# A change to a kernel

A Trainium2 kernel in raw Bass. Each change is traced through the code before it is run; then its result is given, and at the end why.

## The inputs

From the reference program:

~~~python
kernel_name = 'mk_decoder_preln_d1_seqx_r8_0c2698'
~~~

The reference program's inputs, by name, type and shape:

~~~text
x: float32 [4, 512, 128]
ctx_1024: float32 [4, 154, 128]
L0_attn_W_in: float32 [128, 512]
L0_attn_conv_w: float32 [256, 4]
L0_attn_conv_b: float32 [256]
L0_attn_W_xproj: float32 [256, 96]
L0_attn_W_dt: float32 [64, 256]
L0_attn_b_dt: float32 [256]
L0_attn_A_log: float32 [256, 16]
L0_attn_Dp: float32 [256]
L0_attn_W_out: float32 [256, 128]
L0_xattn_Wq1: float32 [16, 128, 8]
L0_xattn_bq1: float32 [16, 8]
L0_xattn_Wk1: float32 [16, 128, 8]
L0_xattn_bk1: float32 [16, 8]
L0_xattn_Wv1: float32 [16, 128, 8]
L0_xattn_bv1: float32 [16, 8]
L0_xattn_Wo1: float32 [128, 128]
L0_xattn_bo1: float32 [128]
L0_xattn_Wq2: float32 [16, 128, 8]
L0_xattn_bq2: float32 [16, 8]
L0_xattn_Wk2: float32 [16, 128, 8]
L0_xattn_bk2: float32 [16, 8]
L0_xattn_Wv2: float32 [16, 128, 8]
L0_xattn_bv2: float32 [16, 8]
L0_xattn_Wo2: float32 [128, 128]
L0_xattn_bo2: float32 [128]
L0_ffn_Wr: float32 [128, 8]
L0_ffn_br: float32 [8]
L0_ffn_W1: float32 [8, 128, 512]
L0_ffn_b1: float32 [8, 512]
L0_ffn_W2: float32 [8, 512, 128]
L0_ffn_b2: float32 [8, 128]
~~~

## The kernel

This version passes the check below. Parts that the changes do not touch are left out, as marked.

~~~python
from contextlib import ExitStack
import concourse.bass as bass
from concourse import mybir
FP32 = mybir.dt.float32
BF16 = mybir.dt.bfloat16
ALU = mybir.AluOpType
ACT = mybir.ActivationFunctionType
AX = mybir.AxisListType
P = 128
B, L, D = 4, 512, 128
T = L // P
DI, DT = 256, 2
RING = 3
N = 16
RANK = 64
CONV = 4
H, HD = 16, 8
SK, SKP = 154, 160
TAIL = SKP - P
PARTS = 3
PROD = PARTS * PARTS * HD
AUG = 96
KAUG = AUG + PARTS
GH = 4
E, FF = 8, 512
FC = FF // P
FIRST, REST = 9, 51
POOL_ONCE, DVE_ONCE = 33, 8
M_STAT, M_XN, M_CONV, M_BC, M_DT, M_YZ = 9, 13, 21, 26, 29, 33
A_STAT, A_XN, A_V1, A_NM, A_V2 = 9, 13, 17, (21, 34), 30
A_OUT = 39
F_STAT, F_XN, F_LOGITS, F_WT, F_ACC = 9, 13, 16, 23, 24
QK_BANK = (6, 5)
SCALE = float(HD) ** -0.5
NEG = -3.0e38
EPS = 1e-5
SNAP = 16
H1_RING = FC + 2
PT_HEADS = 6
CAUSAL = sum((L - P * j) for j in range(T))
PT_AT = [0, 512, 1024, 896]
PT_UNITS = [(0, 512, [0]), (512, 512, [1, 3]), (1024, 256, [2])]
class Batch:
    def __init__(self, turn, lead):
        self.turn, self.lead = turn, lead
        self.index = turn + lead
        self.first = isinstance(turn, int) and turn + lead == 0
class Signal:
    def __init__(self, nc, ctx, name, per_batch):
        self.name, self.per_batch = name, per_batch
        self.sem = ctx.enter_context(nc.semaphore(name))
        self.seen = 0
        self.here = 0
    def start(self):
        self.here = 0
    def at(self, b, k):
        return b.turn * self.per_batch + (b.lead * self.per_batch + k)
    def by(self, instruction, amount=1):
        instruction.then_inc(self.sem, amount)
        self.seen += amount
        self.here += amount
    def settle(self, engine, b, but=0):
        engine.wait_ge(self.sem, self.at(b, self.here - but))
def merge(*chains):
    placed = []
    for lead, chain in chains:
        total, at = sum(w for *_, w in chain), 0.0
        for name, k, w in chain:
            placed.append(((at + w / 2) / total, lead, name, k))
            at += w
    return [(lead, name, k) for _, lead, name, k in sorted(placed, key=lambda step: step[0])]
def decoder_kernel(nc, x, ctx_tokens, W_in, conv_w, conv_b, W_xproj, W_dt, b_dt, A_log, Dp, W_out,
                   Wq1, bq1, Wk1, bk1, Wv1, bv1, Wo1, bo1, Wq2, bq2, Wk2, bk2, Wv2, bv2, Wo2, bo2,
                   Wr, br, W1, b1, W2, b2, q_scratch, k_scratch, out):
    ctx = ExitStack()
    with ctx:
        def sb(name, shape, dt=FP32):
            return ctx.enter_context(nc.sbuf_tensor(name, shape, dt))
        signals = []
        def sig(name, per_batch):
            signals.append(Signal(nc, ctx, name, per_batch))
            return signals[-1]
        def once(name):
            return ctx.enter_context(nc.semaphore(name))
        w_in = sb("w_in", [P, 2 * DI])
        w_xp = sb("w_xp", [P, DT, AUG])
        w_bc = sb("w_bc", [P, DT, PARTS, 2 * N])
        w_dt = sb("w_dt", [AUG, DI])
        w_out = sb("w_out", [P, DT, D])
        cw = sb("cw", [P, DT, CONV])
        cb = sb("cb", [P, DT])
        bdt = sb("bdt", [P, DT])
        a_neg = sb("a_neg", [P, DT, N])
        a_log = sb("a_log", [P, DT, N])
        dp = sb("dp", [P, DT])
        wq, wk, wv, wo = ([sb(f"w{c}{i}", [P, D]) for i in (1, 2)] for c in "qkvo")
        bq, bk, bocol = ([sb(f"b{c}{i}", [P, 1]) for i in (1, 2)] for c in ("q", "k", "oc"))
        bvrow = [sb(f"bv{i}r", [P, D]) for i in (1, 2)]
        bo2row = sb("bo2r", [P, D])
        wr = sb("wr", [P, E])
        brrow = sb("brr", [P, E])
        w1 = sb("w1", [P, E, FF])
        w2 = sb("w2", [P, E, FC, D])
        b1c = sb("b1c", [P, E, FC])
        b2r = sb("b2r", [E, D])
        ident = sb("ident", [P, P])
        identb = sb("identb", [P, P], BF16)
        mask_q = sb("mask_q", [P, P], BF16)
        mask_k = sb("mask_k", [P, P], BF16)
        select = sb("select", [AUG, 2 * N], BF16)
        eps = sb("eps", [P, 1])
        prefer = sb("prefer", [P, E])
        x_tok = sb("x_tok", [P, T, D])
        mst = sb("mst", [P, T, 6])
        mmv = sb("mmv", [P, T, 2])
        mrs = sb("mrs", [P, T])
        xin = sb("xin", [P, DT, CONV - 1 + L])
        conv = sb("conv", [P, DT, L])
        sz = sb("sz", [P, DT, L])
        mxn = sz[:, 0, :].rearrange("p (t d) -> p t d", t=T)
        xc = sb("xc", [P, DT, L])
        bcs = sb("bcs", [AUG, L], BF16)
        bcm = sb("bcm", [AUG, L], BF16)
        spa = conv
        dts = sb("dts", [P, DT, L])
        u = sb("u", [P, DT, L])
        mxnT = u[:, 0, :]
        dA = sb("dA", [P, 2, DT, L])
        st = sb("st", [P, RING, DT, L])
        xdbl = st[0:AUG, RING - 1, 0, :]
        bcr = st[0:AUG, RING - 1, 1, :]
        ysum = yz = conv
        x1 = sb("x1", [P, T, D])
        ast = sb("ast", [P, T, 6])
        amv = sb("amv", [P, T, 2])
        ars = sb("ars", [P, T])
        axn = sb("axn", [P, T, D])
        axnT = sb("axnT", [P, L])
        ctok = sb("ctok", [P, 2, D])
        ctxT = sb("ctxT", [P, P])
        ctx4 = sb("ctx4", [P, GH, TAIL])
        ot = sb("ot", [P, GH, L])
        qp = ot[:, 0:3, :].bitcast(BF16).rearrange("p a (b t) -> p (a b) t", t=L).rearrange("p (i j) t -> p i j t", i=2)
        q_stack = sb("q_stack", [P, H, L], BF16)
        k_stack = sb("k_stack", [P, H, L], BF16)
        k2_stack = sb("k2_stack", [P, H, SKP], BF16)
        v1a = sb("v1a", [P, T, H, 32])
        v2a = sb("v2a", [P, H, 32])
        v2b = sb("v2b", [P, H, 32])
        negm = sb("negm", [P, T, H])
        nmr = sb("nmr", [P, T, H])
        nmp = sb("nmp", [P, T, PARTS, H], BF16)
        nmT = sb("nmT", [PARTS * H, L], BF16)
        pt = sb("pt", [P, PT_HEADS * CAUSAL])
        pth = pt[:, :].rearrange("p (s c) -> p s c", s=PT_HEADS)
        qf = pt[:, 0:2 * L].rearrange("p (i t) -> p i t", i=2)
        qr = pt[:, 2 * L:4 * L].rearrange("p (i t) -> p i t", i=2)
        orc = sb("orc", [P, T, H])
        otok = axn
        oT = axn[:, :, :].rearrange("p t d -> p (t d)")
        hT = axnT
        x2 = x1
        lg = sb("lg", [P, T, E])
        lmx = sb("lmx", [P, T])
        lex = sb("lex", [P, T, E])
        lsm = sb("lsm", [P, T])
        gate = sb("gate", [P, T])
        oneh = sb("oneh", [P, T, E])
        wte = sb("wte", [P, T, E])
        acc = sb("acc", [P, T, D])
        fst = sb("fst", [P, T, 6])
        fmv = sb("fmv", [P, T, 2])
        frs = sb("frs", [P, T])
        h1 = sb("h1", [P, H1_RING, L])
        fxn = h1[:, H1_RING - 1, :].rearrange("p (t d) -> p t d", t=T)
        fxnT = sb("fxnT", [P, L])
        wteT = h1[0:E, H1_RING - 1, :]
        def cross(g, n):
            at = ((GH + 1) * (g % 2) + n) * L
            return pt[:, at:at + L]
        ps = ctx.enter_context(nc.psum_tensor("ps", [P, 8, 512], FP32))
        loaded = once("loaded")
        loaded_rest = once("loaded_rest")
        pool_once = once("pool_once")
        dve_once = once("dve_once")
        act_once = once("act_once")
        turned = once("turned")
        SELF_MAX = []
        for i in range(T):
            per_bank = L // (P * (i + 1))
            SELF_MAX += [(i, h0, per_bank) for h0 in range(0, H, per_bank)]
        CROSS_MAX = [(i, h0, min(3, H - h0)) for i in range(T) for h0 in range(0, H, 3)]
        x_in = sig("x_in", 16)
        m_dve = sig("m_dve", M_YZ)
        m_rstd = sig("m_rstd", 2)
        m_xnt_ps = sig("m_xnt_ps", 1)
        m_xnt = sig("m_xnt", 1)
        m_xz = sig("m_xz", 4)
        m_xin = sig("m_xin", 2)
        m_silu = sig("m_silu", 2)
        m_xp_ps = sig("m_xp_ps", 2)
        m_xdbl = sig("m_xdbl", 1)
        m_dt_ps = sig("m_dt_ps", 2)
        m_soft = sig("m_soft", 4)
        b_bc = sig("b_bc", N)
        c_bc = sig("c_bc", N)
        decay = sig("decay", N)
        driven = sig("driven", N)
        scanned = sig("scanned", 2 * N)
        weighed = sig("weighed", N)
        summed = sig("summed", N)
        m_out_ps = sig("m_out_ps", 1)
        m_x1 = sig("m_x1", 1)
        ctx_in = sig("ctx_in", 32)
        a_dve = sig("a_dve", A_OUT)
        f_dve = sig("f_dve", F_ACC)
        a_x2 = sig("a_x2", 1)
        a_rstd = sig("a_rstd", 2)
        a_xnt_ps = sig("a_xnt_ps", 1)
        a_xnt = sig("a_xnt", 1)
        qk_ps = sig("qk_ps", 4)
        v_ps = sig("v_ps", 2)
        qk_act = sig("qk_act", 12)
        qk_parts = sig("qk_parts", 8)
        spilled = sig("spilled", 64)
        stacked = sig("stacked", 256)
        s_max_ps = sig("s_max_ps", len(SELF_MAX) + len(CROSS_MAX))
        s_max = sig("s_max", len(SELF_MAX) + len(CROSS_MAX))
        nm_ps = sig("nm_ps", 2)
        nm_sb = sig("nm_sb", 2)
        nm_in = sig("nm_in", 96)
        sc_ps = sig("sc_ps", 3 * H + 5 * H // GH)
        probs = sig("probs", 3 * H + 5 * H // GH)
        pv_ps = sig("pv_ps", 2 * H // GH)
        pv_sb = sig("pv_sb", 2 * H // GH)
        ot_ps = sig("ot_ps", 2 * T)
        o_tok = sig("o_tok", 2 * T)
        oT_ps = sig("oT_ps", 2)
        oT_sb = sig("oT_sb", 2)
        hT_ps = sig("hT_ps", 1)
        hT_sb = sig("hT_sb", 1)
        ct_ps = sig("ct_ps", 1)
        ct_sb = sig("ct_sb", 2)
        o2_ps = sig("o2_ps", 1)
        f_rstd = sig("f_rstd", 2)
        f_xnt_ps = sig("f_xnt_ps", 1)
        f_xnt = sig("f_xnt", 1)
        lg_ps = sig("lg_ps", 1)
        lg_exp = sig("lg_exp", 1)
        wt_ps = sig("wt_ps", 1)
        wt_sb = sig("wt_sb", 1)
        b2_ps = sig("b2_ps", 1)
        h1_ps = sig("h1_ps", E * FC)
        h1_act = sig("h1_act", E * FC)
        ye_ps = sig("ye_ps", E)
        ye_acc = sig("ye_acc", E)
        acc_free = sig("acc_free", 16)
        MAMBA = [("m_norm", 0, 5), ("m_norm2", 0, 4), ("m_in", 0, 5), ("m_conv", 0, 7), ("m_proj", 0, 8), ("m_soft", 0, 8)]
        for n in range(N):
            MAMBA += [("scan", n, 2)] + [("drive", n + 1, 2)] * (n + 1 < N) + [("weigh", n, 2)]
        MAMBA += [("m_out", 0, 4), ("m_out2", 0, 4)]
        ATTEND = [("a_norm", 0, 4), ("a_norm2", 0, 3), ("qkv", 0, 6), ("stack", 0, 12)]
        ATTEND += [("smax", g, 0.8) for g in range(len(SELF_MAX))] + [("negm", 0, 8)]
        ATTEND += [("exp", r, 0.8) for r in range(3 * H)] + [("pv", H // GH - 1, 4)]
        ATTEND += [("o_norm", 0, 4), ("q2", 0, 6), ("stack", 1, 12)]
        ATTEND += [("cmax", g, 0.8) for g in range(len(CROSS_MAX))] + [("negm", 1, 8)]
        ATTEND += [("cexp", r, 1) for r in range((GH + 1) * H // GH)] + [("cpv", H // GH - 1, 3)]
        ATTEND += [("o_norm", 1, 5), ("o_out", 0, 3)]
        FEED = [("f_norm", 0, 1), ("f_norm2", 0, 3), ("f_logits", 0, 3), ("up", 0, 2), ("f_logits2", 0, 3), ("up", 1, 2),
                ("f_route", 0, 4), ("up", 2, 2), ("f_bias", 0, 3), ("up", 3, 2)]
        for e in range(1, E + 1):
            for f in range(FC):
                FEED += [("up", FC * e + f, 1.5)] * (e < E)
                if f < 2:
                    FEED += [("down", T * (e - 1) + 2 * f, 1.5), ("down", T * (e - 1) + 2 * f + 1, 1.5)]
        FEED += [("store", 0, 1)]
        STEPS = merge((2, MAMBA), (1, ATTEND), (0, FEED))
        def walk(engine, steps, ahead=None):
            def turn(t, leads, copy=None):
                mine = [step for step in STEPS if step[0] in leads and step[1] in steps]
                for n, (lead, name, k) in enumerate(mine):
                    if n % SNAP == 0 and not isinstance(t, int) and not ahead:
                        engine.reg_mov(copy, t)
                        t = engine.snap(copy)
                    steps[name](Batch(t, lead), k)
            turn(-2, (2,))
            turn(-1, (2, 1))
            with engine.register("turn") as copy, engine.Fori(0, B - 2) as t:
                if ahead:
                    ahead(t)
                turn(t, (2, 1, 0), copy)
            turn(B - 2, (1, 0))
            turn(B - 1, (0,))
        ctx.enter_context(nc.allow_non_contiguous_dma(reason="biases go to partitions once"))
        block = ctx.enter_context(nc.Block())
        @block.sync
        def _(sp):
            first = [
                (w_in[:, :], W_in), (w_xp[:, :, :], W_xproj.rearrange("(d p) e -> p d e", p=P)),
                (w_dt[0:RANK, :], W_dt), (w_out[:, :, :], W_out.rearrange("(d p) e -> p d e", p=P)),
                (cw[:, :, :], conv_w.rearrange("(d p) k -> p d k", p=P)),
                (cb[:, :], conv_b.rearrange("(d p) -> p d", p=P)),
                (bdt[:, :], b_dt.rearrange("(d p) -> p d", p=P)),
                (a_log[:, :, :], A_log.rearrange("(d p) n -> p d n", p=P)),
                (dp[:, :], Dp.rearrange("(d p) -> p d", p=P)),
            ]
            rest = []
            for i, (q, k, v, o) in enumerate([(Wq1, Wk1, Wv1, Wo1), (Wq2, Wk2, Wv2, Wo2)]):
                for to, w in ((acc[:, 2 * i, :], q), (acc[:, 2 * i + 1, :], k), (wv[i][:, :], v)):
                    rest.append((to.rearrange("d (h e) -> d h e", h=H), w.rearrange("h d e -> d h e")))
                rest.append((wo[i][:, :], o))
            for i, (q, k, v, o) in enumerate([(bq1, bk1, bv1, bo1), (bq2, bk2, bv2, bo2)]):
                for e in range(HD):
                    rest.append((bq[i][e * H:(e + 1) * H, :], q[:, e:e + 1]))
                    rest.append((bk[i][e * H:(e + 1) * H, :], k[:, e:e + 1]))
                rest.append((bvrow[i][:, :], v.rearrange("h e -> (h e)").partition_broadcast(P)))
                rest.append((bocol[i][:, :], o.rearrange("(e o) -> e o", o=1)))
            rest += [
                (bo2row[:, :], bo2.partition_broadcast(P)), (wr[:, :], Wr), (brrow[:, :], br.partition_broadcast(P)),
                (w1[:, :, :], W1.rearrange("e h f -> h e f")),
                (w2[:, :, :, :], W2.rearrange("e (c p) h -> p e c h", p=P)),
                (b1c[:, :, :], b1.rearrange("e (c p) -> p e c", p=P)), (b2r[:, :], b2),
            ]
            assert len(first) == FIRST and len(rest) == REST
            def m_norm(b, _):
                if not b.first:
                    sp.wait_ge(a_dve.sem, a_dve.at(b, T + 1 - a_dve.per_batch))
                x_in.by(sp.dma_start(x_tok[:, :, :], x[b.index].rearrange("(t p) d -> p t d", p=P)), 16)
                if b.first:
                    for to, src in rest:
                        sp.dma_start(to, src).then_inc(loaded_rest, 16)
            def a_norm(b, _):
                sp.wait_ge(ct_ps.sem, ct_ps.at(b, 0))
                ctx_in.by(sp.dma_start(ctok[:, 0, :], ctx_tokens[b.index, 0:P, :]), 16)
                ctx_in.by(sp.dma_start(ctok[0:SK - P, 1, :], ctx_tokens[b.index, P:SK, :]), 16)
            def stack(b, a):
                width, ks = ((L, k_stack), (SK, k2_stack))[a]
                q_of = q_scratch.rearrange("j (e h) t -> (j e) h t", h=H)
                k_of = k_scratch.rearrange("j (e h) t -> (j e) h t", h=H)[:, :, 0:width]
                sp.wait_ge(qk_parts.sem, qk_parts.at(b, 4 * a + 3))
                spilled.by(sp.dma_start(q_scratch.rearrange("j r t -> r j t"), qp[:, 0, :, :]), 16)
                sp.wait_ge(qk_parts.sem, qk_parts.at(b, 4 * a + 4))
                spilled.by(sp.dma_start(k_scratch[:, :, 0:width].rearrange("j r t -> r j t"), qp[:, 1, :, 0:width]), 16)
                sp.wait_ge(sc_ps.sem, sc_ps.at(b, 3 * H * a))
                sp.wait_ge(spilled.sem, spilled.at(b, 32 * a + 32))
                rows = PARTS * HD
                for rep in range(PARTS):
                    at, turn, cut = rep * rows, rep * HD, (PARTS - rep) * HD
                    stacked.by(sp.dma_start(q_stack[at:at + rows, :, :], q_of), 16)
                    stacked.by(sp.dma_start(ks[at:at + cut, :, 0:width], k_of[turn:rows]), 16)
                    if rep:
                        stacked.by(sp.dma_start(ks[at + cut:at + rows, :, 0:width], k_of[0:turn]), 16)
                sp.wait_ge(stacked.sem, stacked.at(b, 128 * (a + 1)))
            def negm_rows(b, a):
                sp.wait_ge(nm_sb.sem, nm_sb.at(b, a + 1))
                for j in range(PARTS):
                    nm_in.by(sp.dma_start(q_stack[AUG + j:AUG + j + 1, :, :], nmT[j * H:(j + 1) * H, :]), 16)
            def store(b, _):
                sp.wait_ge(ye_acc.sem, ye_acc.at(b, E))
                acc_free.by(sp.dma_start(out[b.index].rearrange("(t p) d -> p t d", p=P), acc[:, :, :]), 16)
            def ahead(t):
                m, a, f = Batch(t, 2), Batch(t, 1), Batch(t, 0)
                values = [x[m.index].offset, out[f.index].offset, ctx_tokens[a.index, 0:P, :].offset, ctx_tokens[a.index, P:SK, :].offset]
                values = [v * 4 for v in values]
                values += [a_dve.at(m, T + 1 - a_dve.per_batch), ct_ps.at(a, 0), ye_acc.at(f, E)]
                for i in range(2):
                    values += [qk_parts.at(a, 4 * i + 3), qk_parts.at(a, 4 * i + 4), sc_ps.at(a, 3 * H * i), spilled.at(a, 32 * i + 32),
                               stacked.at(a, 128 * (i + 1)), nm_sb.at(a, i + 1)]
                for v in values:
                    sp.lower_val(v)
            for to, src in first:
                sp.dma_start(to, src).then_inc(loaded, 16)
            walk(sp, {"m_norm": m_norm, "a_norm": a_norm, "stack": stack, "negm": negm_rows, "store": store}, ahead)
            sp.wait_ge(acc_free.sem, acc_free.at(Batch(B, 0), 16))
        @block.gpsimd
        def _(pool):
            pool.memset(ident[:, :], 0.0).then_inc(pool_once, 1)
            pool.memset(mask_q[:, :], 0.0).then_inc(pool_once, 1)
            pool.memset(mask_k[:, :], 0.0).then_inc(pool_once, 1)
            pool.memset(select[:, :], 0.0).then_inc(pool_once, 1)
            pool.wait_ge(pool_once, 4)
            pool.affine_select(out=ident[:, :], in_=ident[:, :], compare_op=ALU.not_equal, fill=1.0,
                               base=0, pattern=[[-1, P]], channel_multiplier=1).then_inc(pool_once, 1)
            pool.affine_select(out=mask_q[:, :], in_=mask_q[:, :], compare_op=ALU.is_ge, fill=NEG,
                               base=0, pattern=[[-1, P]], channel_multiplier=1).then_inc(pool_once, 1)
            pool.affine_select(out=mask_k[:, :], in_=mask_k[:, :], compare_op=ALU.is_ge, fill=NEG,
                               base=0, pattern=[[1, P]], channel_multiplier=-1).then_inc(pool_once, 1)
            for j in range(PARTS):
                pool.affine_select(out=select[:, :], in_=select[:, :], compare_op=ALU.not_equal, fill=1.0,
                                   base=-2 * N * j, pattern=[[-1, 2 * N]], channel_multiplier=1).then_inc(pool_once, 1)
                pool.wait_ge(pool_once, 8 + j)
            for e in range(E):
                pool.memset(prefer[:, e:e + 1], float(E - e)).then_inc(pool_once, 1)
            for view in (v1a, v2a, v2b, q_stack, k_stack, k2_stack):
                pool.memset(view[(slice(None),) * len(view.shape)], 0.0).then_inc(pool_once, 1)
            pool.memset(ctx4[:, :, :], 0.0).then_inc(pool_once, 1)
            pool.wait_ge(pool_once, 25)
            ones = [v1a[:, :, :, HD:HD + 1], v2a[:, :, HD:HD + 1]]
            ones += [v2b[32 * c:32 * c + SK - P, :, :].rearrange("p (g c) x -> p g c x", c=GH)[:, :, c, HD:HD + 1] for c in range(GH)]
            ones += [k_stack[AUG:P, :, :], k2_stack[AUG:P, :, 0:SK]]
            for n, view in enumerate(ones):
                pool.memset(view, 1.0).then_inc(pool_once, 1)
                pool.wait_ge(pool_once, 26 + n)
            pool.wait_ge(loaded_rest, REST * 16)
            for i, to in enumerate((wq[0], wk[0], wq[1], wk[1])):
                if i == 3:
                    pool.wait_ge(turned, 3)
                copy = pool.tensor_copy(to[:, :].rearrange("d (e h) -> d h e", h=H),
                                        acc[:, i, :].rearrange("d (h e) -> d h e", h=H))
                copy.then_inc(*((turned, 1) if i < 3 else (acc_free.sem, 16)))
            def split(b, a):
                width = (L, SK)[a]
                for i, w in ((0, L), (1, width)):
                    pool.wait_ge(qk_act.sem, qk_act.at(b, 6 * a + 2 * i + 2))
                    pool.wait_ge(qk_parts.sem, qk_parts.at(b, 4 * a))
                    qk_parts.by(pool.tensor_tensor(qr[:, i, 0:w], qf[:, i, 0:w], qp[:, i, 0, 0:w], ALU.subtract))
                for i, w in ((0, L), (1, width)):
                    pool.wait_ge(qk_act.sem, qk_act.at(b, 6 * a + 5 + i))
                    qk_parts.by(pool.tensor_tensor(qp[:, i, 2, 0:w], qr[:, i, 0:w], qp[:, i, 1, 0:w], ALU.subtract))
            def add_state(b, n):
                if n == 0:
                    summed.start()
                else:
                    pool.wait_ge(weighed.sem, weighed.at(b, n + 1))
                    summed.settle(pool, b)
                    summed.by(pool.tensor_tensor(ysum[:, :, :], st[:, 0, :, :] if n == 1 else ysum[:, :, :],
                                                 st[:, n % RING, :, :], ALU.add), 2 if n == 1 else 1)
            walk(pool, {"weigh": add_state, "qkv": lambda b, _: split(b, 0), "q2": lambda b, _: split(b, 1)})
        @block.scalar
        def _(act):
            act.wait_ge(loaded, FIRST * 16)
            nc.scalar.activation(a_neg[:, :, :], a_log[:, :, :], ACT.Exp).then_inc(act_once, 1)
            nc.scalar.preload_act_table_set("natural_log_exp_and_others")
            act.wait_ge(dve_once, DVE_ONCE)
            act.wait_ge(pool_once, POOL_ONCE)
            def rstd(b, sig, mv, rs, have, at):
                act.wait_ge(have.sem, have.at(b, at))
                sig.by(nc.scalar.activation(rs[:, :], mv[:, :, 1], ACT.Ln, bias=eps[:, 0:1]))
                act.wait_ge(sig.sem, sig.at(b, 1))
                sig.by(nc.scalar.activation(rs[:, :], rs[:, :], ACT.Exp, scale=-0.5))
            def m_norm(b, _):
                rstd(b, m_rstd, mmv, mrs, m_dve, M_STAT)
            def m_in(b, _):
                act.wait_ge(m_xnt_ps.sem, m_xnt_ps.at(b, 1))
                m_xnt.by(nc.scalar.copy(mxnT[:, :], ps[:, 2, :]))
                for d in range(DT):
                    act.wait_ge(m_xz.sem, m_xz.at(b, d + 1))
                    m_xin.by(nc.scalar.copy(xin[:, d, CONV - 1:], ps[:, 2 + d, :]))
            def m_conv(b, _):
                act.wait_ge(m_xz.sem, m_xz.at(b, 4))
                act.wait_ge(m_dve.sem, m_dve.at(b, 0))
                m_silu.by(nc.scalar.activation(sz[:, :, :], ps[:, 2:4, :], ACT.Silu))
                act.wait_ge(m_dve.sem, m_dve.at(b, M_CONV))
                m_silu.by(nc.scalar.activation(xc[:, :, :], conv[:, :, :], ACT.Silu))
                nc.scalar.preload_act_table_set("natural_log_exp_and_others")
            def m_proj(b, _):
                act.wait_ge(m_xp_ps.sem, m_xp_ps.at(b, 1))
                m_xdbl.by(nc.scalar.copy(xdbl[:, :], ps[0:AUG, 2, :]))
            def m_softplus(b, _):
                for d in range(DT):
                    act.wait_ge(m_dt_ps.sem, m_dt_ps.at(b, d + 1))
                    m_soft.by(nc.scalar.activation(spa[:, d, :], ps[:, 2 + d, :], ACT.Abs, bias=bdt[:, d:d + 1]))
                act.wait_ge(m_soft.sem, m_soft.at(b, 2))
                m_soft.by(nc.scalar.activation(spa[:, :, :], spa[:, :, :], ACT.Exp, scale=-1.0))
                act.wait_ge(m_soft.sem, m_soft.at(b, 3))
                m_soft.by(nc.scalar.activation(spa[:, :, :], spa[:, :, :], ACT.Ln, bias=1.0))
            def scan(b, n):
                if n == 0:
                    act.wait_ge(m_dve.sem, m_dve.at(b, M_DT))
                act.wait_ge(scanned.sem, scanned.at(b, max(DT * (n - 1), 0)))
                for d in range(DT):
                    last = nc.scalar.activation(dA[:, n % 2, d, 1:], dts[:, d, 1:], ACT.Exp, scale=a_neg[:, d, n:n + 1])
                decay.by(last)
            def a_norm(b, _):
                rstd(b, a_rstd, amv, ars, a_dve, A_STAT)
            def qkv(b, _):
                act.wait_ge(a_xnt_ps.sem, a_xnt_ps.at(b, 1))
                a_xnt.by(nc.scalar.copy(axnT[:, :], ps[:, 4, :]))
                act.wait_ge(ct_ps.sem, ct_ps.at(b, 1))
                ct_sb.by(nc.scalar.copy(ctxT[:, :], ps[:, 5, 0:P]))
                ct_sb.by(nc.scalar.copy(ctx4[:, :, 0:SK - P], ps[:, 5, P:SK].unsqueeze(1).to_broadcast([P, GH, SK - P])))
                split(b, 0)
            def split(b, a):
                width = (L, SK)[a]
                if a == 0:
                    act.wait_ge(loaded_rest, REST * 16)
                for i, (w, bias) in enumerate(((L, bq[a]), (width, bk[a]))):
                    act.wait_ge(qk_ps.sem, qk_ps.at(b, 2 * a + i + 1))
                    act.wait_ge(qk_parts.sem, qk_parts.at(b, 4 * a))
                    qk_act.by(nc.scalar.activation(qf[:, i, 0:w], ps[:, QK_BANK[i], 0:w], ACT.Identity, bias=bias[:, 0:1]))
                    act.wait_ge(spilled.sem, spilled.at(b, 32 * a))
                    qk_act.by(nc.scalar.activation(qp[:, i, 0, 0:w], ps[:, QK_BANK[i], 0:w], ACT.Identity, bias=bias[:, 0:1]))
                for i, w in enumerate((L, width)):
                    act.wait_ge(qk_parts.sem, qk_parts.at(b, 4 * a + i + 1))
                    qk_act.by(nc.scalar.copy(qp[:, i, 1, 0:w], qr[:, i, 0:w]))
            def negm_rows(b, a):
                act.wait_ge(nm_ps.sem, nm_ps.at(b, a + 1))
                act.wait_ge(nm_in.sem, nm_in.at(b, 48 * a))
                nm_sb.by(nc.scalar.copy(nmT[:, :], ps[0:PARTS * H, 4, :]))
            def exp(b, r):
                h, (at, w, _) = r // 3, PT_UNITS[r % 3]
                act.wait_ge(pv_ps.sem, pv_ps.at(b, (h - PT_HEADS) // GH + 1 if h >= PT_HEADS else 0))
                act.wait_ge(sc_ps.sem, sc_ps.at(b, r + 1))
                probs.by(nc.scalar.activation(pth[:, h % PT_HEADS, at:at + w], ps[:, 4 + r % 2, 0:w], ACT.Exp, scale=SCALE))
            def cexp(b, m):
                g, r = m // (GH + 1), 3 * H + m
                act.wait_ge(pv_ps.sem, pv_ps.at(b, H // GH + g - 1))
                act.wait_ge(sc_ps.sem, sc_ps.at(b, r + 1))
                probs.by(nc.scalar.activation(cross(g, m % (GH + 1)), ps[:, 4 + r % 2, :], ACT.Exp, scale=SCALE))
            def o_norm(b, a):
                act.wait_ge(oT_ps.sem, oT_ps.at(b, a + 1))
                oT_sb.by(nc.scalar.copy(oT[:, :], ps[:, 4, :]))
            def q2(b, _):
                act.wait_ge(hT_ps.sem, hT_ps.at(b, 1))
                hT_sb.by(nc.scalar.activation(hT[:, :], ps[:, 5, :], ACT.Identity, bias=bocol[0][:, 0:1]))
                split(b, 1)
            def f_norm(b, _):
                rstd(b, f_rstd, fmv, frs, f_dve, F_STAT)
            def f_logits(b, _):
                act.wait_ge(f_xnt_ps.sem, f_xnt_ps.at(b, 1))
                f_xnt.by(nc.scalar.copy(fxnT[:, :], ps[:, 7, :]))
            def f_logits2(b, _):
                act.wait_ge(f_dve.sem, f_dve.at(b, F_LOGITS))
                lg_exp.by(nc.scalar.activation(lex[:, :, :], lg[:, :, :], ACT.Exp))
            def f_route(b, _):
                act.wait_ge(wt_ps.sem, wt_ps.at(b, 1))
                wt_sb.by(nc.scalar.copy(wteT[:, :], ps[0:E, 7, :]))
            def up(b, c):
                if c >= H1_RING:
                    act.wait_ge(ye_ps.sem, ye_ps.at(b, (c - H1_RING) // FC + 1))
                act.wait_ge(h1_ps.sem, h1_ps.at(b, c + 1))
                h1_act.by(nc.scalar.activation(h1[:, c % H1_RING, :], ps[:, c % 2, :], ACT.Relu,
                                               bias=b1c[:, c // FC, c % FC:c % FC + 1]))
            walk(act, {"m_norm": m_norm, "m_in": m_in, "m_conv": m_conv, "m_proj": m_proj, "m_soft": m_softplus, "scan": scan,
                  "a_norm": a_norm, "qkv": qkv, "negm": negm_rows, "exp": exp, "o_norm": o_norm,
                  "q2": q2, "cexp": cexp, "f_norm": f_norm, "f_logits": f_logits, "f_logits2": f_logits2, "f_route": f_route,
                  "up": up})
        @block.vector
        def _(dve):
# ... lines 540 to 550 left out
            def norm_stats(b, sig, src, st, mv, between):
                for t in range(T):
                    sig.by(nc.vector.bn_stats(st[:, t, :], src[:, t, :]))
                sig.settle(dve, b)
                sig.by(between())
                for t in range(T):
                    sig.by(nc.vector.bn_aggr(mv[:, t, :], st[:, t, :]))
                sig.settle(dve, b)
            def norm_scale(b, sig, have, src, mv, rs, to):
                dve.wait_ge(have.sem, have.at(b, 2))
                for t in range(T):
                    sig.by(nc.vector.tensor_scalar(to[:, t, :], src[:, t, :], mv[:, t, 0:1], rs[:, t:t + 1],
                                                   ALU.subtract, ALU.mult))
            def m_norm(b, _):
                m_dve.start()
                dve.wait_ge(x_in.sem, x_in.at(b, 16))
                norm_stats(b, m_dve, x_tok, mst, mmv,
                           lambda: nc.vector.memset(xin[:, :, 0:CONV - 1], 0.0))
            def m_norm2(b, _):
                norm_scale(b, m_dve, m_rstd, x_tok, mmv, mrs, mxn)
# ... lines 571 to 606 left out
            def drive(b, n):
                dve.wait_ge(b_bc.sem, b_bc.at(b, n + 1))
                dve.wait_ge(summed.sem, summed.at(b, max(n - RING + 1, 0)))
                driven.by(nc.vector.tensor_tensor(st[:, n % RING, :, :], u[:, :, :],
                                                  ps[:, 2, :].unsqueeze(1).to_broadcast([P, DT, L]), ALU.mult))
            def scan(b, n):
                dve.wait_ge(decay.sem, decay.at(b, n + 1))
                dve.wait_ge(driven.sem, driven.at(b, n + 1))
                for d in range(DT):
                    scanned.by(nc.vector.tensor_tensor_scan(st[:, n % RING, d, :], dA[:, n % 2, d, :], st[:, n % RING, d, :],
                                                            0.0, ALU.mult, ALU.add))
            def weigh(b, n):
                dve.wait_ge(c_bc.sem, c_bc.at(b, n + 1))
                dve.wait_ge(scanned.sem, scanned.at(b, DT * (n + 1)))
                weighed.by(nc.vector.tensor_tensor(st[:, n % RING, :, :], st[:, n % RING, :, :],
                                                   ps[:, 3, :].unsqueeze(1).to_broadcast([P, DT, L]), ALU.mult))
            def m_out(b, _):
                dve.wait_ge(summed.sem, summed.at(b, N))
                for d in range(DT):
                    m_dve.by(nc.vector.scalar_tensor_tensor(out=yz[:, d, :], in0=xc[:, d, :], scalar=dp[:, d:d + 1],
                                                            in1=ysum[:, d, :], op0=ALU.mult, op1=ALU.add))
                dve.wait_ge(m_silu.sem, m_silu.at(b, 1))
                m_dve.settle(dve, b)
                m_dve.by(nc.vector.tensor_tensor(yz[:, :, :], yz[:, :, :], sz[:, :, :], ALU.mult))
                assert m_dve.here == M_YZ
            def m_out2(b, _):
                dve.wait_ge(m_out_ps.sem, m_out_ps.at(b, 1))
                m_x1.by(nc.vector.tensor_tensor(x_tok[:, :, :], x_tok[:, :, :], ps[:, 2, :].rearrange("p (t d) -> p t d", t=T), ALU.add))
            def a_norm(b, _):
                a_dve.start()
                dve.wait_ge(m_x1.sem, m_x1.at(b, 1))
                if not b.first:
                    dve.wait_ge(f_dve.sem, f_dve.at(b, T + 1 - f_dve.per_batch))
                norm_stats(b, a_dve, x_tok, ast, amv, lambda: nc.vector.tensor_copy(x1[:, :, :], x_tok[:, :, :]))
                assert a_dve.here == A_STAT
            def a_norm2(b, _):
                norm_scale(b, a_dve, a_rstd, x1, amv, ars, axn)
                assert a_dve.here == A_XN
            def qkv(b, _):
                dve.wait_ge(loaded_rest, REST * 16)
                dve.wait_ge(v_ps.sem, v_ps.at(b, 1))
                dve.wait_ge(pv_ps.sem, pv_ps.at(b, 0))
                for t in range(T):
                    a_dve.by(nc.vector.tensor_tensor(v1a[:, t, :, 0:HD], ps[:, 4, t * P:(t + 1) * P].rearrange("p (h e) -> p h e", h=H),
                                                     bvrow[0][:, :].rearrange("p (h e) -> p h e", h=H), ALU.add))
                assert a_dve.here == A_V1
            def smax(b, g):
                i, h0, n = SELF_MAX[g]
                dve.wait_ge(s_max_ps.sem, s_max_ps.at(b, g + 1))
                s_max.by(nc.vector.tensor_reduce(negm[:, i, h0:h0 + n],
                                                 ps[:, 4 + g % 3, :].rearrange("p (c k) -> p c k", k=P * (i + 1))
                                                 if n * P * (i + 1) == L else ps[:, 4 + g % 3, 0:P * (i + 1)].unsqueeze(1),
                                                 AX.X, ALU.max, negate=True))
            def cmax(b, g):
                i, h0, n = CROSS_MAX[g]
                dve.wait_ge(s_max_ps.sem, s_max_ps.at(b, len(SELF_MAX) + g + 1))
                s_max.by(nc.vector.tensor_reduce(negm[:, i, h0:h0 + n],
                                                 ps[:, 4 + g % 3, 0:n * SK].rearrange("p (c k) -> p c k", k=SK),
                                                 AX.X, ALU.max, negate=True))
            def negm_rows(b, a):
                dve.wait_ge(s_max.sem, s_max.at(b, (len(SELF_MAX), len(SELF_MAX) + len(CROSS_MAX))[a]))
                a_dve.by(nc.vector.tensor_copy(nmp[:, :, 0, :], negm[:, :, :]))
                a_dve.settle(dve, b)
                a_dve.by(nc.vector.tensor_tensor(nmr[:, :, :], negm[:, :, :], nmp[:, :, 0, :], ALU.subtract))
                a_dve.settle(dve, b)
                a_dve.by(nc.vector.tensor_copy(nmp[:, :, 1, :], nmr[:, :, :]))
                a_dve.settle(dve, b)
                a_dve.by(nc.vector.tensor_tensor(nmp[:, :, 2, :], nmr[:, :, :], nmp[:, :, 1, :], ALU.subtract))
                a_dve.settle(dve, b)
                assert a_dve.here == A_NM[a]
            def take_pv(b, a, g):
                n = a * (H // GH) + g
                dve.wait_ge(pv_ps.sem, pv_ps.at(b, n + 1))
                dve.wait_ge(ot_ps.sem, ot_ps.at(b, T * a))
                pv_sb.by(nc.vector.tensor_copy(ot[:, g, :], ps[:, 6, :]))
            def exp(b, r):
                if r >= 3 * GH and r % (3 * GH) == 6:
                    take_pv(b, 0, r // (3 * GH) - 1)
            def cexp(b, m):
                if m > GH and m % (GH + 1) == 3:
                    take_pv(b, 1, m // (GH + 1) - 1)
            def o_norm(b, a):
                for i in range(T):
                    dve.wait_ge(ot_ps.sem, ot_ps.at(b, T * a + i + 1))
                    o = ps[:, 4 + i % 3, :].rearrange("p (h x) -> p h x", x=32)
                    a_dve.by(nc.vector.reciprocal(orc[:, i, :].unsqueeze(2), o[:, :, HD:HD + 1]))
                    a_dve.settle(dve, b)
                    o_tok.by(nc.vector.tensor_tensor(otok[:, i, :].rearrange("p (h e) -> p h e", h=H), o[:, :, 0:HD],
                                                     orc[:, i, :].unsqueeze(2).to_broadcast([P, H, HD]), ALU.mult))
            def o_out(b, _):
                dve.wait_ge(o2_ps.sem, o2_ps.at(b, 1))
                a_dve.by(nc.vector.tensor_tensor(x1[:, :, :], x1[:, :, :], ps[:, 5, :].rearrange("p (t d) -> p t d", t=T), ALU.add))
                a_dve.settle(dve, b)
                a_x2.by(nc.vector.tensor_tensor(x1[:, :, :], x1[:, :, :], bo2row[:, :].unsqueeze(1).to_broadcast([P, T, D]), ALU.add))
                assert a_dve.here == A_OUT
            def q2(b, _):
                dve.wait_ge(v_ps.sem, v_ps.at(b, 2))
                a_dve.by(nc.vector.tensor_tensor(v2a[:, :, 0:HD], ps[:, 4, 0:P].rearrange("p (h e) -> p h e", h=H),
# ... lines 705 to 713 left out
            def f_norm(b, _):
                f_dve.start()
                dve.wait_ge(a_x2.sem, a_x2.at(b, 1))
                dve.wait_ge(acc_free.sem, acc_free.at(b, 16))
                norm_stats(b, f_dve, x1, fst, fmv, lambda: nc.vector.tensor_copy(acc[:, :, :], x1[:, :, :]))
                assert f_dve.here == F_STAT
            def f_norm2(b, _):
                norm_scale(b, f_dve, f_rstd, acc, fmv, frs, fxn)
                assert f_dve.here == F_XN
            def route(b, part):
                chain = lambda ins: (f_dve.by(ins), f_dve.settle(dve, b))
                wide = lambda col: col[:, :].unsqueeze(2).to_broadcast([P, T, E])
                row = lambda r: r[:, :].unsqueeze(1).to_broadcast([P, T, E])
                if part == 0:
                    dve.wait_ge(lg_ps.sem, lg_ps.at(b, 1))
                    chain(nc.vector.tensor_tensor(lg[:, :, :], ps[:, 7, 0:T * E].rearrange("p (t e) -> p t e", t=T), row(brrow), ALU.add))
                    chain(nc.vector.tensor_reduce(lmx[:, :], lg[:, :, :], AX.X, ALU.max))
                    chain(nc.vector.tensor_tensor(lg[:, :, :], lg[:, :, :], wide(lmx), ALU.subtract))
                    assert f_dve.here == F_LOGITS
                elif part == 1:
                    chain(nc.vector.tensor_scalar(oneh[:, :, :], lg[:, :, :], 0.0, None, ALU.is_equal))
                    chain(nc.vector.tensor_tensor(oneh[:, :, :], oneh[:, :, :], row(prefer), ALU.mult))
                    chain(nc.vector.tensor_reduce(lmx[:, :], oneh[:, :, :], AX.X, ALU.max))
                    chain(nc.vector.tensor_tensor(oneh[:, :, :], oneh[:, :, :], wide(lmx), ALU.is_equal))
                    dve.wait_ge(lg_exp.sem, lg_exp.at(b, 1))
                    chain(nc.vector.tensor_reduce(lsm[:, :], lex[:, :, :], AX.X, ALU.add))
                    chain(nc.vector.reciprocal(gate[:, :], lsm[:, :]))
                    chain(nc.vector.tensor_tensor(wte[:, :, :], oneh[:, :, :], wide(gate), ALU.mult))
                    assert f_dve.here == F_WT
                else:
                    dve.wait_ge(b2_ps.sem, b2_ps.at(b, 1))
                    chain(nc.vector.tensor_tensor(acc[:, :, :], acc[:, :, :], ps[:, 7, :].rearrange("p (t d) -> p t d", t=T), ALU.add))
                    assert f_dve.here == F_ACC
            def add_expert(b, n):
                if n % T < T - 1:
                    return
                e = n // T
                dve.wait_ge(ye_ps.sem, ye_ps.at(b, e + 1))
# ... lines 752 to 758 left out
            walk(dve, {"m_norm": m_norm, "m_norm2": m_norm2, "m_conv": m_conv, "m_proj": m_proj, "m_soft": m_softplus, "scan": scan,
                  "drive": drive, "weigh": weigh, "m_out": m_out, "m_out2": m_out2,
                  "a_norm": a_norm, "a_norm2": a_norm2, "qkv": qkv, "smax": smax, "negm": negm_rows, "exp": exp,
                  "pv": lambda b, g: take_pv(b, 0, g), "o_norm": o_norm, "q2": q2, "cmax": cmax, "cexp": cexp,
                  "cpv": lambda b, g: take_pv(b, 1, g), "o_out": o_out,
                  "f_norm": f_norm, "f_norm2": f_norm2, "f_logits2": lambda b, _: route(b, 0),
                  "f_route": lambda b, _: route(b, 1), "f_bias": lambda b, _: route(b, 2), "down": add_expert})
        @block.tensor
        def _(pe):
# ... lines 768 to 771 left out
            def tr(to, src, n=P):
                return nc.tensor.transpose(to, src, ident[0:n, 0:n])
            def m_norm(b, _):
                pe.wait_ge(m_dve.sem, m_dve.at(b, M_XN))
                pe.wait_ge(m_x1.sem, m_x1.at(b, 0))
                for t in range(T):
                    last = tr(ps[:, 2, t * P:(t + 1) * P], mxn[:, t, :])
                m_xnt_ps.by(last)
            def m_in(b, _):
                pe.wait_ge(m_xnt.sem, m_xnt.at(b, 1))
                for c in range(2 * DT):
                    if c >= DT:
                        pe.wait_ge(m_xin.sem, m_xin.at(b, c - DT + 1))
                    m_xz.by(mm(ps[:, 2 + c % DT, :], w_in[:, c * P:(c + 1) * P], mxnT[:, :], start=True, stop=True))
# ... lines 786 to 799 left out
            def m_softplus(b, _):
                pe.wait_ge(m_dve.sem, m_dve.at(b, M_BC))
                spread_b(b, 0)
            def spread_b(b, n):
                if n == 0:
                    pe.wait_ge(m_soft.sem, m_soft.at(b, 2))
                    pe.wait_ge(m_dve.sem, m_dve.at(b, M_DT))
                pe.wait_ge(driven.sem, driven.at(b, n))
                b_bc.by(mm(ps[:, 2, :], select[:, n:n + 1].to_broadcast([AUG, P]), bcs[:, :], start=True, stop=True))
            def scan(b, n):
                if n == 0:
                    pe.wait_ge(m_dve.sem, m_dve.at(b, M_DT))
                pe.wait_ge(weighed.sem, weighed.at(b, n))
                c_bc.by(mm(ps[:, 3, :], select[:, N + n:N + n + 1].to_broadcast([AUG, P]), bcs[:, :], start=True, stop=True))
            def m_out(b, _):
                pe.wait_ge(m_dve.sem, m_dve.at(b, M_YZ))
                for t in range(T):
                    for d in range(DT):
                        last = mm(ps[:, 2, t * P:(t + 1) * P], yz[:, d, t * P:(t + 1) * P], w_out[:, d, :],
                                  start=(d == 0), stop=(d == DT - 1))
                m_out_ps.by(last)
            def a_norm2(b, _):
                pe.wait_ge(a_dve.sem, a_dve.at(b, A_XN))
                pe.wait_ge(a_x2.sem, a_x2.at(b, 0))
                for t in range(T):
                    last = tr(ps[:, 4, t * P:(t + 1) * P], axn[:, t, :])
                a_xnt_ps.by(last)
                pe.wait_ge(ctx_in.sem, ctx_in.at(b, 32))
                tr(ps[:, 5, 0:P], ctok[:, 0, :])
                ct_ps.by(tr(ps[:, 5, P:SK], ctok[0:SK - P, 1, :], SK - P))
            def qkv(b, _):
                pe.wait_ge(loaded_rest, REST * 16)
                pe.wait_ge(acc_free.sem, 16)
                pe.wait_ge(a_xnt.sem, a_xnt.at(b, 1))
                qk_ps.by(mm(ps[:, QK_BANK[0], :], wq[0][:, :], axnT[:, :], start=True, stop=True))
                for t in range(T):
                    last = mm(ps[:, 4, t * P:(t + 1) * P], axnT[:, t * P:(t + 1) * P], wv[0][:, :], start=True, stop=True)
                v_ps.by(last)
                pe.wait_ge(ct_sb.sem, ct_sb.at(b, 2))
                qk_ps.by(mm(ps[:, QK_BANK[1], :], wk[0][:, :], axnT[:, :], start=True, stop=True))
            def smax(b, g):
                i, h0, per = SELF_MAX[g]
                w = P * (i + 1)
                if g == 0:
# ... lines 844 to 855 left out
                s_max_ps.by(last)
            def cmax(b, g):
                i, h0, n = CROSS_MAX[g]
                if g == 0:
                    pe.wait_ge(stacked.sem, stacked.at(b, 256))
# ... lines 861 to 863 left out
                else:
                    pe.wait_ge(s_max.sem, s_max.at(b, len(SELF_MAX) + g - 2))
                for m in range(n):
                    last = mm(ps[:, 4 + g % 3, m * SK:(m + 1) * SK], q_stack[0:AUG, h0 + m, i * P:(i + 1) * P],
                              k2_stack[0:AUG, h0 + m, 0:SK], start=True, stop=True)
                s_max_ps.by(last)
            def negm_rows(b, a):
                pe.wait_ge(a_dve.sem, a_dve.at(b, A_NM[a]))
                for i in range(T):
                    last = mm(ps[0:PARTS * H, 4, i * P:(i + 1) * P], nmp[:, i, :, :].rearrange("p j h -> p (j h)"), identb[:, :],
                              start=True, stop=True)
                nm_ps.by(last)
            def times_v(b, g, tiles=range(T)):
                if tiles[0] == 0:
                    pe.wait_ge(probs.sem, probs.at(b, 3 * GH * (g + 1)))
                    pe.wait_ge(pv_sb.sem, pv_sb.at(b, g))
                for j in tiles:
                    for c in range(GH):
                        last = mm(ps[32 * c:32 * c + 32, 6, j * P:L], v1a[:, j, GH * g + c, :],
                                  pth[:, (GH * g + c) % PT_HEADS, PT_AT[j]:PT_AT[j] + L - j * P], start=(j == 0), stop=(j == T - 1))
                if tiles[-1] == T - 1:
                    pv_ps.by(last)
            def exp(b, r):
                h, (base, _, tiles) = r // 3, PT_UNITS[r % 3]
                if r >= 3 * GH and 3 <= r % (3 * GH) < 3 + T:
# ... lines 889 to 898 left out
                firsts = ps[:, 4 + r % 2, :].rearrange("p (n q) -> p n q", q=P)
                firsts = firsts[:, 0:1, :] if len(tiles) == 1 else firsts[:, 0:T:T - 1, :]
                last = mm(firsts, identb[:, :], mask_k[:, :].unsqueeze(1).to_broadcast([P, len(tiles), P]),
                          start=False, stop=True)
                sc_ps.by(last)
            def times_v2(b, g, parts=(0, 1)):
# ... lines 905 to 909 left out
                if parts[-1] == 1:
                    for c in range(GH):
                        last = mm(ps[32 * c:32 * c + 32, 6, :], v2b[:, GH * g + c, :], cross(g, GH), start=False, stop=True)
                    pv_ps.by(last)
            def cexp(b, m):
                g, n = m // (GH + 1), m % (GH + 1)
                r = 3 * H + m
# ... lines 917 to 930 left out
                sc_ps.by(last)
            def o_norm(b, a):
                pe.wait_ge(pv_sb.sem, pv_sb.at(b, (a + 1) * H // GH))
                pe.wait_ge(probs.sem, probs.at(b, (3 * H, 3 * H + (GH + 1) * H // GH)[a]))
# ... lines 935 to 943 left out
                oT_ps.by(last)
            def o_out(b, _):
                pe.wait_ge(oT_sb.sem, oT_sb.at(b, 2))
                for i in range(T):
                    last = mm(ps[:, 5, i * P:(i + 1) * P], oT[:, i * P:(i + 1) * P], wo[1][:, :], start=True, stop=True)
                o2_ps.by(last)
            def q2(b, _):
                pe.wait_ge(oT_sb.sem, oT_sb.at(b, 1))
                hT_ps.by(mm(ps[:, 5, :], wo[0][:, :], oT[:, :], start=True, stop=True))
# ... lines 953 to 959 left out
            def f_norm2(b, _):
                pe.wait_ge(f_dve.sem, f_dve.at(b, F_XN))
                for t in range(T):
                    last = tr(ps[:, 7, t * P:(t + 1) * P], fxn[:, t, :])
                f_xnt_ps.by(last)
            def f_logits(b, _):
                pe.wait_ge(f_xnt.sem, f_xnt.at(b, 1))
                for t in range(T):
                    last = mm(ps[:, 7, t * E:(t + 1) * E], fxnT[:, t * P:(t + 1) * P], wr[:, :], start=True, stop=True)
                lg_ps.by(last)
            def f_route(b, _):
                pe.wait_ge(f_dve.sem, f_dve.at(b, F_WT))
                for t in range(T):
                    last = mm(ps[0:E, 7, t * P:(t + 1) * P], wte[:, t, :], ident[:, :], start=True, stop=True)
                wt_ps.by(last)
            def f_bias(b, _):
                pe.wait_ge(wt_sb.sem, wt_sb.at(b, 1))
                for t in range(T):
                    last = mm(ps[:, 7, t * P:(t + 1) * P], wteT[:, t * P:(t + 1) * P], b2r[:, :], start=True, stop=True)
                b2_ps.by(last)
            def up(b, c):
                e, f = c // FC, c % FC
                if c >= 2:
                    pe.wait_ge(h1_act.sem, h1_act.at(b, c - 1))
                h1_ps.by(mm(ps[:, c % 2, :], w1[:, e, f * P:(f + 1) * P], fxnT[:, :], start=True, stop=True))
# ... lines 985 to 996 left out
            walk(pe, {"m_norm2": m_norm, "m_in": m_in, "m_proj": m_proj, "m_soft": m_softplus, "scan": scan,
                      "drive": spread_b, "m_out": m_out, "a_norm2": a_norm2, "qkv": qkv, "smax": smax, "negm": negm_rows, "exp": exp, "pv": times_v,
                      "o_norm": o_norm, "q2": q2, "cmax": cmax, "cexp": cexp, "cpv": times_v2, "o_out": o_out,
                      "f_norm2": f_norm2, "f_logits": f_logits, "f_route": f_route, "f_bias": f_bias, "up": up, "down": down})
        for s in signals:
            assert s.seen == 3 * s.per_batch, (s.name, s.seen, s.per_batch)
_INS = ["x", "ctx_1024", "L0_attn_W_in", "L0_attn_conv_w", "L0_attn_conv_b", "L0_attn_W_xproj", "L0_attn_W_dt",
# ... lines 1004 to 1008 left out
def kernel(**inputs):
# ... lines 1010 to 1015 left out
    for name in _INS:
        a = _np.ascontiguousarray(inputs[name])
        arrays[f"in_{name}"] = a
        args.append(nc.dram_tensor(f"in_{name}", a.shape, _mybir.dt.from_np(a.dtype), kind="ExternalInput").ap())
    for name in ("q_scratch", "k_scratch"):
        args.append(nc.dram_tensor(name, (PARTS, P, L), _mybir.dt.bfloat16, kind="Internal").ap())
    args.append(nc.dram_tensor("out_x", (B, L, D), _mybir.dt.float32, kind="ExternalOutput").ap())
    decoder_kernel(nc, *args)
    return _run(nc, [arrays], core_ids=[0]).results[0]["out_x"]
~~~

## The check

Each version is built for the chip and then run in the instruction-level simulator with its race detector on. The run must end, and the outputs must be finite and agree with the reference within bounds. A version can fail by a data race, a semaphore race, a deadlock, NaN or inf, wrong values, a read of memory that it has not written, or a refusal by the build. The simulator fills memory that was never written with NaN and refuses most reads of bytes that still belong to an earlier tile.

## Change 1, to the kernel above

~~~diff
--- before.py
+++ after.py
@@ -61,14 +61,21 @@
         self.here += amount
     def settle(self, engine, b, but=0):
         engine.wait_ge(self.sem, self.at(b, self.here - but))
-def merge(*chains):
-    placed = []
-    for lead, chain in chains:
-        total, at = sum(w for *_, w in chain), 0.0
-        for name, k, w in chain:
-            placed.append(((at + w / 2) / total, lead, name, k))
+def merge(main, *others):
+    lead, chain = main
+    placed = [(float(i), lead, name, k) for i, (name, k, *_) in enumerate(chain)]
+    for n, (lead, other) in enumerate(others):
+        rooms = [step[2 + n] for step in chain]
+        total, at = sum(w for *_, w in other), 0.0
+        i, before = 0, 0.0
+        for name, k, w in other:
+            wanted = (at + w / 2) / total * sum(rooms)
+            while before + rooms[i] < wanted:
+                before += rooms[i]
+                i += 1
+            placed.append((i + (wanted - before) / rooms[i], lead, name, k))
             at += w
-    return [(lead, name, k) for _, lead, name, k in sorted(placed, key=lambda step: step[0])]
+    return [step[1:] for step in sorted(placed, key=lambda step: step[0])]
 def decoder_kernel(nc, x, ctx_tokens, W_in, conv_w, conv_b, W_xproj, W_dt, b_dt, A_log, Dp, W_out,
                    Wq1, bq1, Wk1, bk1, Wv1, bv1, Wo1, bo1, Wq2, bq2, Wk2, bk2, Wv2, bv2, Wo2, bo2,
                    Wr, br, W1, b1, W2, b2, q_scratch, k_scratch, out):
@@ -259,13 +266,13 @@
         for n in range(N):
             MAMBA += [("scan", n, 2)] + [("drive", n + 1, 2)] * (n + 1 < N) + [("weigh", n, 2)]
         MAMBA += [("m_out", 0, 4), ("m_out2", 0, 4)]
-        ATTEND = [("a_norm", 0, 4), ("a_norm2", 0, 3), ("qkv", 0, 6), ("stack", 0, 12)]
-        ATTEND += [("smax", g, 0.8) for g in range(len(SELF_MAX))] + [("negm", 0, 8)]
-        ATTEND += [("exp", r, 0.8) for r in range(3 * H)] + [("pv", H // GH - 1, 4)]
-        ATTEND += [("o_norm", 0, 4), ("q2", 0, 6), ("stack", 1, 12)]
-        ATTEND += [("cmax", g, 0.8) for g in range(len(CROSS_MAX))] + [("negm", 1, 8)]
-        ATTEND += [("cexp", r, 1) for r in range((GH + 1) * H // GH)] + [("cpv", H // GH - 1, 3)]
-        ATTEND += [("o_norm", 1, 5), ("o_out", 0, 3)]
+        ATTEND = [("a_norm", 0, 3, 2), ("a_norm2", 0, 2, 2), ("qkv", 0, 5, 5), ("stack", 0, 15, 16)]
+        ATTEND += [("smax", g, 0.15, 0.05) for g in range(len(SELF_MAX))] + [("negm", 0, 8, 8)]
+        ATTEND += [("exp", r, 0.1, 0.7) for r in range(3 * H)] + [("pv", H // GH - 1, 2, 3)]
+        ATTEND += [("o_norm", 0, 4, 3), ("q2", 0, 5, 5), ("stack", 1, 15, 16)]
+        ATTEND += [("cmax", g, 0.25, 0.1) for g in range(len(CROSS_MAX))] + [("negm", 1, 8, 8)]
+        ATTEND += [("cexp", r, 0.3, 0.7) for r in range((GH + 1) * H // GH)] + [("cpv", H // GH - 1, 2, 2)]
+        ATTEND += [("o_norm", 1, 4, 3), ("o_out", 0, 2, 2)]
         FEED = [("f_norm", 0, 1), ("f_norm2", 0, 3), ("f_logits", 0, 3), ("up", 0, 2), ("f_logits2", 0, 3), ("up", 1, 2),
                 ("f_route", 0, 4), ("up", 2, 2), ("f_bias", 0, 3), ("up", 3, 2)]
         for e in range(1, E + 1):
@@ -274,7 +281,7 @@
                 if f < 2:
                     FEED += [("down", T * (e - 1) + 2 * f, 1.5), ("down", T * (e - 1) + 2 * f + 1, 1.5)]
         FEED += [("store", 0, 1)]
-        STEPS = merge((2, MAMBA), (1, ATTEND), (0, FEED))
+        STEPS = merge((1, ATTEND), (0, FEED), (2, MAMBA))
         def walk(engine, steps, ahead=None):
             def turn(t, leads, copy=None):
                 mine = [step for step in STEPS if step[0] in leads and step[1] in steps]
~~~

### Trace

1. Hunks in order.
- `merge` is rewritten. The first chain becomes `main`, its steps placed at `float(i)`. Each other chain is placed inside the room weights `step[2 + n]` of the main chain. It touches only the order of steps, hence every engine's queue order.
- `ATTEND` entries now carry two weights each, the first for the first other chain and the second for the second. Step names and k values are unchanged.
- `STEPS = merge((1, ATTEND), (0, FEED), (2, MAMBA))`: ATTEND (lead 1) is main, FEED (lead 0) uses weight 0, and MAMBA (lead 2) uses weight 1.
- No buffer, bank, shape or semaphore constant changes.

2. Does the rewritten function still give `(lead, name, k)`? The placed tuples, as in `(float(i), lead, name, k)`, and `step[1:]` give that triple. `for i, (name, k, *_) in enumerate(chain)` unpacks four-element tuples, and `for name, k, w in other` unpacks the three-element FEED and MAMBA tuples. Each chain keeps its own order, and the step counts are the same, so `assert s.seen == 3 * s.per_batch` is unaffected. That closes.

3. Weight sums.
- SELF_MAX has 4+8+16+16 = 44 entries and CROSS_MAX has 4*6 = 24.
- Rooms for FEED: 3+2+5+15 = 25; 44*0.15 = 6.6; 8; 48*0.1 = 4.8; 2; 4+5+15 = 24; 24*0.25 = 6; 8; 20*0.3 = 6; 2; 4+2 = 6. The total is 98.4.
- Rooms for MAMBA: 25+2.2+8+33.6+3+24+2.4+8+14+2+5 = 127.2.
- FEED total: head 25, seven experts of 12 = 84, last 6, store 1, giving 116.
- MAMBA total: 37+94+8 = 139.
- `wanted` never exceeds the room total, since the last step's midpoint is below 1. The `while` therefore stays in range: store wants 115.5/116*98.4 = 97.98, and m_out2 wants 137/139*127.2 = 125.4.

4. MAMBA against ATTEND. The sync engine's `m_norm` waits `a_dve.at(b, T + 1 - a_dve.per_batch)`. For lead 2 in turn t this is t*39 + 78 + 5 - 39 = 39t + 44, the fifth increment of batch t+1's `a_norm`, which runs in the same turn. Is `a_norm` ahead of `m_norm` on the vector queue? `a_norm` sits at 0.0. `m_norm` wants 2.5/139*127.2 = 2.288. That passes rooms[0] = 2, so it sits at 1 + 0.288/2 = 1.144. The vector queue reaches `a_norm` first. In turn -1 the wait value is 5, met by batch 0's `a_norm`. This edge closes.

5. FEED against ATTEND. The vector `a_norm` has:
`dve.wait_ge(m_x1.sem, m_x1.at(b, 1))`
`if not b.first: dve.wait_ge(f_dve.sem, f_dve.at(b, T + 1 - f_dve.per_batch))`
It guards x1: the `tensor_copy(x1, x_tok)` may not overwrite x1 before the previous batch's `f_norm` has copied it to acc. With `F_ACC` = 24 and lead 1, the value is 24t + 24 + 5 - 24 = 24t + 5. The lead-0 `f_norm` of turn t takes f_dve from 24t through four bn_stats and the copy to 24t + 5. So `a_norm` of turn t needs `f_norm` of the same turn.

6. Which one is earlier on the vector queue? In the old order `f_norm` sat at 0.5/116 = 0.0043. The old ATTEND total is 190.8, so `a_norm` sat at 2/190.8 = 0.0105, and `f_norm` came first. In the new order `a_norm` sits at exactly 0.0. `f_norm` wants 0.5/116*98.4 = 0.424 with rooms[0] = 3, so it sits at 0.141. The order is now `a_norm` (0.0), then `f_norm` (0.141), then `a_norm2` (1.0). The pair is reversed.

7. Running it by turns.
- Turn -2: lead 2 only, batch 0, no such wait.
- Turn -1: leads 2 and 1. `a_norm` is for index 0 with an int turn, so `b.first` is true and the wait is skipped. The FEED chain does not run. This turn's cross wait is the one closed in step 4.
- Turn 0, in `engine.Fori(0, B - 2)`: t is not an int, so `first` is False. The vector queue's first step is `a_norm` for batch 1. m_x1 must reach 2, which turn -1's `m_out2` supplies. Then it waits f_dve >= 24*0 + 5 = 5.
- f_dve is 0 at that point.

8. Could anything else raise f_dve? It is incremented through `f_dve.by` in `norm_stats`, `norm_scale` and `route`, called from vector `f_norm`, `f_norm2` and the route parts. All are FEED steps on the vector queue, behind `a_norm`. `f_dve.start()` resets only a Python counter. Some vector lines are left out, but the final assertion `s.seen == 3 * s.per_batch` fixes one traced turn's f_dve at 24. `F_STAT` = 9, `F_XN` = 13 and on to `F_ACC` = 24 account for all of them. A block's instructions run in the order written on one engine, so the wait blocks all that follows it. The vector engine stops for good.

9. Do the other engines free it? Sync `m_norm` for batch 2 needs a_dve >= 44, which comes from the stopped `a_norm`. Scalar `f_norm` waits f_dve >= 9, and PE `f_norm2` waits f_dve >= 13. Nothing outside the vector queue produces f_dve, so the whole block comes to rest.

10. Could a race show earlier? Before turn 0 only MAMBA and ATTEND run. They use PSUM banks 2-3 and 4-6. The x_tok reload is ordered by the a_dve wait of step 4. The moved steps keep their semaphore waits, and the waits do not depend on the interleaving. No earlier conflict appears on the printed lines.

11. Weighing. The certain fault on every schedule is the vector engine waiting in turn 0 at `a_norm` for f_dve >= 5, which only its own later `f_norm` can supply. No data race or wrong value is found before it. The forecast is a deadlock.

Verdict before the run: it deadlocks (chance of passing: 2 in 100).

### Result

The version deadlocked.

~~~text
DeadlockException: Deadlock detected!
simulate(): machine quiescent with 18 timeline(s) still parked — deadlock:
  Core 0: DVE waits for an instruction of its own.
  The program has branches, so an instruction said to be still to come may never run.
  Core 0: DVE is stuck at I-3135 (BNStats, kernel.py:560): f_dve (Sem129) is 0 and must be >= 5. DVE I-3160 (BNStats, kerne
~~~

## Trying a fix

Steps 6 to 8 found it: DVE, stuck at `f_dve` 0, must see 5, supplied only by the queued `f_norm`. The message is cut. The repair must place `f_norm` before `a_norm`, still before `m_norm`; an ATTEND entry with room only for FEED does this, keeping the guard on `x1`.

~~~diff
--- before.py
+++ after.py
@@ -267,5 +267,5 @@
             MAMBA += [("scan", n, 2)] + [("drive", n + 1, 2)] * (n + 1 < N) + [("weigh", n, 2)]
         MAMBA += [("m_out", 0, 4), ("m_out2", 0, 4)]
-        ATTEND = [("a_norm", 0, 3, 2), ("a_norm2", 0, 2, 2), ("qkv", 0, 5, 5), ("stack", 0, 15, 16)]
+        ATTEND = [("begin", 0, 0.5, 0), ("a_norm", 0, 3, 2), ("a_norm2", 0, 2, 2), ("qkv", 0, 5, 5), ("stack", 0, 15, 16)]
         ATTEND += [("smax", g, 0.15, 0.05) for g in range(len(SELF_MAX))] + [("negm", 0, 8, 8)]
         ATTEND += [("exp", r, 0.1, 0.7) for r in range(3 * H)] + [("pv", H // GH - 1, 2, 3)]
~~~

FEED's rooms total 98.9, so `f_norm` wants 0.426 and sits at 0.853, before `a_norm` at 1. MAMBA has no room in `begin`; `m_norm` sits at 2.144, still behind `a_norm`. No engine has a step `begin`, so no count changes, and the zero room is never a divisor. The remaining risk is a hazard in the new interleaving that the deadlock hid, likely small because the printed chains share only `x_tok` and `x1`, both guarded. Chance of passing: 90 in 100.

The patched version passed the check.

The run confirms that the new order ends the deadlock; the patched version was not run on a chip. It cures the fault, and the guard on `x1` stays. It gives up little: on the vector queue `a_norm` no longer opens a turn that runs FEED, and FEED's keys shift as its rooms grow to 98.9. A repair could instead move the start at `float(i)` in `merge`. "share only `x_tok` and `x1`" is too narrow: `ident`, `eps` and `ps` are shared too.

## Why change 1 failed

The rule comes from the code: a wait in one engine's in-order queue cannot be met by an increment that stands later in that queue. Before the change, the keys of the old `merge` put `f_norm` ahead of `a_norm`, and that order protected the wait.

A chip would hang too (not run): the semaphore can never rise, and the Trainium skill's hang guide names unsatisfiable semaphore waits as a cause of hangs.

The trace in hindsight. The forecast was right, by the real cause. Step 6 decided it, by computing both keys under the old and new `merge`; step 7 then set the wait against the count in turn 0. Step 7's remark that turn -1 has one cross wait is incomplete: `a_norm` also waits there for `m_x1` >= 1, which turn -2's `m_out2` supplies. Recounted, the totals 98.4, 127.2, 116, 139 and 190.8 hold, as do the waits 24t + 5 and 39t + 44. Step 8 faced left-out vector lines and bounded them with `assert s.seen == 3 * s.per_batch`; the message settles that doubt. Step 10 looked for an earlier race on printed lines only; the failing run reported none before it stopped, and the patched version ran to the end and passed.

To carry over. When a change alters how several chains are interleaved into the engines' queues, compute the positions of both ends of every wait between chains. Check that the increments it needs can arrive without a step that stands behind the wait in its own queue, whether directly or through another engine's waits. A start at 0.0 for one chain can put its wait ahead of the step that feeds it.
